# A change to a kernel

A Trainium2 kernel in raw Bass. Each change is traced through the code before it is run; then its result is given, and at the end why.

## The inputs

From the reference program:

~~~python
kernel_name = 'mk_recurrent_d2_jaxref_r4_5af280'
~~~

The reference program's inputs, by name, type and shape:

~~~text
L0_attn_x: float32 [2, 2048, 256]
L0_attn_W_Q: float32 [256, 256]
L0_attn_W_K: float32 [256, 256]
L0_attn_W_V: float32 [256, 256]
L0_attn_W_o: float32 [256, 256]
L0_ffn_centroids: float32 [8, 256]
L0_ffn_ln_g: float32 [8, 256]
L0_ffn_ln_b: float32 [8, 256]
L0_ffn_w1: float32 [8, 1024, 256]
L0_ffn_b1: float32 [8, 1024]
L0_ffn_w2: float32 [8, 256, 1024]
L0_ffn_b2: float32 [8, 256]
L1_attn_Wqkv: float32 [256, 768]
L1_attn_bqkv: float32 [768]
L1_attn_Wproj: float32 [256, 256]
L1_attn_bproj: float32 [256]
L1_ffn_norm_weight: float32 [256]
L1_ffn_gate_weight: bfloat16 [8, 256]
L1_ffn_gate_bias: bfloat16 [8]
L1_ffn_mlp1_weight: bfloat16 [8, 512, 256]
L1_ffn_mlp1_bias: bfloat16 [8, 512]
L1_ffn_mlp2_weight: bfloat16 [8, 256, 256]
L1_ffn_mlp2_bias: bfloat16 [8, 256]
~~~

## The kernel

This version passes the check below. Parts that the changes do not touch are left out, as marked.

~~~python
from contextlib import ExitStack
import numpy as np
import concourse.bass as bass
from concourse import mybir
F32 = mybir.dt.float32
BF16 = mybir.dt.bfloat16
I32 = mybir.dt.int32
U32 = mybir.dt.uint32
ALU = mybir.AluOpType
ACT = mybir.ActivationFunctionType
AX = mybir.AxisListType
P = 128
D = 256
KD = D // P
H = 16
DH = D // H
HG = 4
NG = H // HG
GW = HG * DH
S = 2048
NB = 2
TS = S // P
NT = NB * TS
NU = NG * NB
NE = 8
# ... lines 26 to 30 left out
CH = 512
CT = CH // P
NC = S // CH
NPART = 6
KR = NPART * DH
MR = 2
BIG = -1.0e30
C_ID, C_UP, C_MQ, C_ONE, C_K128, C_SLOT, C_PICK = 0, 128, 256, 384, 512, 576, 656
# ... lines 39 to 50 left out
def rotary_tables():
    inv = np.float32(1.0) / np.float32(10000.0) ** (np.arange(0, DH, 2, dtype=np.float32) / np.float32(DH))
    f = np.arange(S, dtype=np.float32)[:, None] * inv[None, :].astype(np.float32)
    row = np.arange(P) % DH
    lay = lambda a: a.astype(np.float32).T[row // 2]
    return lay(np.cos(f)), lay(np.sin(f)) * np.where(row % 2, 1, -1).astype(np.float32)[:, None]
class Core:
    def __init__(self, nc, stack):
        self.nc, self.stack, self.held = nc, stack, []
    def sb(self, name, shape, dt=F32, stack=None):
        return (stack or self.stack).enter_context(self.nc.sbuf_tensor(name, shape, dt))
    def ps(self, name, cols, dt=F32, stack=None):
        return (stack or self.stack).enter_context(self.nc.psum_tensor(name, [P, cols], dt))
    def sem(self, name):
        return self.stack.enter_context(self.nc.semaphore(name))
    def phase_sem(self, name):
        self.held.append(self.nc.alloc_semaphore(name))
        return self.held[-1]
    def end_phase(self):
        self.nc.clear_and_free_semaphores(self.held)
        self.held = []
        self.nc.all_engine_barrier()
    def dram(self, name, shape, dt=F32):
        return self.nc.dram_tensor(name, shape, dt).ap()
def bc(ap, axis, n):
    ap = ap.unsqueeze(axis)
    shape = list(ap.shape)
    shape[axis] = n
    return ap.to_broadcast(shape)
def load_constants(core, T):
# ... lines 81 to 87 stand in the diff
    zero_done = core.sem("zero_done")
    with nc.Block() as block:
        @block.sync
        def _(sp):
            sp.dma_start(T.cst[:, :], T.cst_dram).then_inc(cst_in, 16)
        @block.gpsimd
        def _(pool):
            pool.memset(T.zero[:, :], 0.0).then_inc(zero_done, 1)
        @block.vector
# ... lines 97 to 104 stand in the diff
    dve.tensor_tensor(var, bs[:, :, 2], bs[:, :, 5], ALU.add).then_inc(merged, 1)
    dve.wait_ge(merged, 6 * call + 3)
    dve.tensor_scalar(mean, mean, 0.5, None, ALU.mult).then_inc(merged, 1)
    dve.tensor_tensor(dif, dif, dif, ALU.mult).then_inc(merged, 1)
    dve.tensor_scalar(var, var, 1.0 / D, EPS, ALU.mult, ALU.add).then_inc(merged, 1)
    dve.wait_ge(merged, 6 * call + 6)
    return dve.scalar_tensor_tensor(var, dif, 0.25, var, ALU.mult, ALU.add)
def norm_project(core, T, L, x_dram, w_dram, X):
    nc = core.nc
# ... lines 114 to 116 left out
    with ExitStack() as st:
        sb = lambda n, s, d=F32: core.sb(f"a{L}_{n}", s, d, st)
        ps = lambda n, c, d=F32: core.ps(f"a{L}_{n}", c, d, st)
        sem = lambda n: core.phase_sem(f"a{L}_{n}")
        w = sb("w", [P, KD, 3 * D])
        bs = [sb(f"bs{k}", [P, NT, 6]) for k in range(2)]
# ... lines 123 to 127 left out
        xT = [sb(f"xT{u}", [P, KD, CH]) for u in range(2)]
        rest_ = [sb(f"rest{u}", [P, CH]) for u in range(2)]
        sp_ = [sb(f"sp{i}", [P, 3, CH], BF16) for i in range(NSP)]
        vs = [sb(f"vs{u}", [P, NG, 2, GW]) for u in range(2)]
        psT = [ps(f"psT{k}", CH) for k in range(KD)]
        NQ = 2 if L else 4
        NV = 2 if L else 1
# ... lines 135 to 148 left out
        hi = sem("hi")
# ... lines 150 to 172 left out
        else:
            cent = sb("cent", [P, KD, NE])
            psC = ps("psC", CH)
            scored = sem("scored")
            aff_left = sem("aff_left")
        tiles = lambda c: range(CT * c, CT * c + CT)
# ... lines 179 to 181 left out
        with nc.Block() as block:
            @block.sync
            def _(sp):
                def load_x(c):
                    sp.dma_start(X[:, CT * c:CT * c + CT, :], xd[:, CT * c:CT * c + CT, :]).then_inc(x_in[c], 16)
# ... lines 187 to 200 left out
                def store_parts(c, blk):
                    n = NBLK * c + blk
                    sp.wait_ge(low, n + 1)
                    dst = T.qk_dram[batch(c)][blk // KD][
# ... lines 205 to 230 left out
            def _(dve):
                calls = [0]
                def statistics(k, c):
# ... lines 234 to 237 left out
                    for t in tiles(c):
                        dve.bn_stats(bs[k][:, t, :], X[:, t, :]).then_inc(stat, 1)
# ... lines 240 to 243 left out
                def normalise(k, c):
                    dve.wait_ge(std_ok[k], c + 1)
                    dve.reciprocal(cols(rstd[k], c), cols(std[k], c)).then_inc(rstd_ok[k], 1)
# ... lines 247 to 276 left out
                def leave_v(c, half):
# ... lines 278 to 281 left out
                    dst = vs[n % 2][:, :, :, :].rearrange("p g t c -> p t g c")
                    src = psV[n % NV][:, :].rearrange("p (t g c) -> p t g c", t=2, g=NG)
# ... lines 284 to 328 left out
            def _(pool):
# ... lines 330 to 333 left out
                for c in range(NCK):
# ... lines 335 to 344 left out
                    if L == 0:
# ... lines 346 to 349 left out
                        lo, end = (SLOT0 + 2) * c // NE, (SLOT0 + 2) * (c + 1) // NE
# ... lines 351 to 355 left out
            def _(act):
# ... lines 357 to 374 left out
                def middle(c, blk):
# ... lines 376 to 473 left out
def scores_of_layer1(core, T):
# ... lines 475 to 477 left out
    with ExitStack() as st:
        sb = lambda n, s, d=F32: core.sb(f"r_{n}", s, d, st)
        ps = lambda n, c, d=F32: core.ps(f"r_{n}", c, d, st)
        sem = lambda n: core.phase_sem(f"r_{n}")
# ... lines 482 to 498 left out
        scored = sem("scored")
# ... lines 500 to 558 left out
def route(core, T, L):
    nc = core.nc
    NCH = L + 1
    NV = NCH * NT
    NS = (SLOT1 if L else SLOT0) + 2
    with ExitStack() as st:
        sb = lambda n, s, d=F32: core.sb(f"t{L}_{n}", s, d, st)
        ps = lambda n, c, d=F32: core.ps(f"t{L}_{n}", c, d, st)
        sem = lambda n: core.phase_sem(f"t{L}_{n}")
# ... lines 568 to 577 left out
        base = sb("base", [P, NE])
        past = sb("past", [P, NS, NE])
        eidf = sb("eidf", [P, NS])
        where = sb("where", [P, NV, NE])
# ... lines 582 to 584 left out
        psS = ps("psS", 512)
        step = sem("step")
# ... lines 587 to 593 left out
        slot = T.cst[:, C_SLOT:C_SLOT + NS]
# ... lines 595 to 678 left out
    rows = T.nf[:, v % NT, :] if L else T.X[:, v, :]
# ... lines 680 to 682 left out
def experts0(core, T):
    nc = core.nc
    with ExitStack() as st:
        sb = lambda n, s, d=F32: core.sb(f"e0_{n}", s, d, st)
        ps = lambda n, c, d=F32: core.ps(f"e0_{n}", c, d, st)
        sem = lambda n: core.phase_sem(f"e0_{n}")
# ... lines 689 to 718 left out
        NS = SLOT0
        with nc.Block() as block:
# ... lines 721 to 766 left out
            def _(act):
# ... lines 768 to 770 left out
                def affine(u, s):
# ... lines 772 to 774 left out
                    for k in range(KD):
                        a = act.activation(xT[u][:, k, :], psT[:, k * P:k * P + P], ACT.Identity,
                                           scale=gbf[:, bass.ds(e * 4 + k, 1)],
# ... lines 778 to 837 left out
def experts1(core, T):
    nc = core.nc
    with ExitStack() as st:
        sb = lambda n, s, d=F32: core.sb(f"e1_{n}", s, d, st)
        ps = lambda n, c, d=F32: core.ps(f"e1_{n}", c, d, st)
        sem = lambda n: core.phase_sem(f"e1_{n}")
        W = 2 * F1
        NPT = 3
# ... lines 846 to 851 left out
        row = sb("row", [P, P], BF16)
# ... lines 853 to 861 left out
        parts = [sb(f"parts{u}", [P, NPT, 2, F1], BF16) for u in range(2)]
        aT = sb("aT", [P, 2, NPT * F1], BF16)
        y = [sb(f"y{u}", [P, 2, D]) for u in range(2)]
        psX = [ps(f"psX{u}", 1024, BF16) for u in range(2)]
# ... lines 866 to 879 left out
        step = sem("step")
# ... lines 881 to 898 left out
        with nc.Block() as block:
# ... lines 900 to 927 left out
            def _(dve):
                dve.sem_inc(clipped, 1)
                pair = psP[:, :].rearrange("p (s f) -> p s f", s=2)
# ... lines 931 to 948 left out
            def _(act):
# ... lines 950 to 984 left out
                def body(n, u):
# ... lines 986 to 998 left out
            def _(pe):
# ... lines 1000 to 1037 left out
                def layer2(n, u):
# ... lines 1039 to 1041 left out
                    for s, e in enumerate(es):
                        dst = psY[u][:, s * D:s * D + D]
# ... lines 1044 to 1056 left out
                def body(n, u):
# ... lines 1058 to 1067 left out
def combine(core, T, L, O, x_dram, w_dram, out_dram):
    nc = core.nc
    NPAIR = NT // 2
    with ExitStack() as st:
        sb = lambda n, s, d=F32: core.sb(f"c{L}_{n}", s, d, st)
        ps = lambda n, c, d=F32: core.ps(f"c{L}_{n}", c, d, st)
        sem = lambda n: core.phase_sem(f"c{L}_{n}")
# ... lines 1075 to 1093 left out
        psS = [ps(f"psS{v}", 512) for v in range(2)]
# ... lines 1095 to 1098 left out
        step = sem("step")
# ... lines 1100 to 1109 left out
        pair = lambda ap, p: ap.rearrange("(t p) d -> p t d", p=P)[:, bass.ds(2 * p, 2), :]
# ... lines 1111 to 1117 left out
        with nc.Block() as block:
            @block.sync
            def _(sp):
# ... lines 1121 to 1125 left out
                def load(p, w4):
                    sp.wait_ge(added, p + 1)
                    sp.dma_start(x[w4][:, :, :], pair(x_dram, p)).then_inc(x_in[w4], 16)
                    sp.wait_ge(mixed, p + 1)
                    sp.dma_start(xn[w4][:, :, :], pair(T.xn_dram, p)).then_inc(x_in[w4], 16)
                def body(p, w4, left):
                    v = w4 % 2
                    sp.wait_ge(added, p + RY + 1)
                    sp.dma_start(pair(out_dram, p), r[v][:, :, :]).then_inc(out[v], 16)
# ... lines 1135 to 1153 left out
            def _(dve):
                dve.sem_inc(mixed, RY)
                dve.sem_inc(biased, 2)
                dve.sem_inc(added, RY)
                NSTEP = 3 if L else 2
                def mix(p, w4):
                    v = w4 % 2
                    va, vb, hb = va2[v], vb2[v], hb2[v]
                    def then(ins, k):
                        ins.then_inc(step, 1)
                        if k:
                            dve.wait_ge(step, NSTEP * p + k)
# ... lines 1166 to 1177 left out
                    else:
# ... lines 1179 to 1189 left out
                        dve.tensor_tensor(fo[v][:, :, :], hb[:, 0], hb[:, 1], ALU.add).then_inc(mixed, 1)
                def finish(p, w4):
# ... lines 1192 to 1194 left out
                    scores = psS[v][:, :].rearrange("p (t d) -> p t d", t=2)
                    if L:
                        dve.tensor_tensor(s0[v][:, :, :], scores, bc(bias[:, :], 1, 2), ALU.add).then_inc(biased, 1)
# ... lines 1198 to 1201 left out
                    else:
                        dve.tensor_tensor(s1[v][:, :, :], scores, g[v][:, :, :], ALU.mult).then_inc(biased, 1)
                        dve.wait_ge(biased, p + 3)
                    dve.wait_ge(out[v], uses(p, v) + 16)
                    dve.tensor_tensor(r[v][:, :, :], s1[v][:, :, :], x[w4][:, :, :], ALU.add).then_inc(added, 1)
                def body(p, w4, left):
# ... lines 1208 to 1211 left out
                if L == 0:
                    dve.wait_ge(alpha_ok, 1)
                    dve.tensor_scalar(be[:, :], al[:, :], -1.0, 1.0, ALU.mult, ALU.add).then_inc(alpha_ok, 1)
# ... lines 1215 to 1220 left out
            def _(act):
                act.sem_inc(oT_ready, 2)
                act.sem_inc(gated, 2)
# ... lines 1224 to 1226 left out
                def stage(p, v):
                    act.wait_ge(turned, p + 1)
                    src = O[:, :, :, :].rearrange("p g t c -> p g (t c)")[:, :, bass.ds(p * (2 * GW), 2 * GW)]
                    act.activation(os_[v][:, :, :].rearrange("p t (g c) -> p g t c", g=NG),
                                   src.rearrange("p g (t c) -> p g t c", t=2), ACT.Copy).then_inc(staged, 1)
                def ahead(p, v):
                    act.wait_ge(turned, p + 3)
                    act.wait_ge(product, p + 1)
                    act.copy(oT[v][:, :, :].rearrange("p t d -> p (t d)"), psT[v][:, :]).then_inc(oT_ready, 1)
# ... lines 1236 to 1238 left out
                def body(p, w4, left):
# ... lines 1240 to 1247 left out
                over_pairs(act, body)
            @block.tensor
            def _(pe):
                pe.sem_inc(turned, 2)
                pe.sem_inc(product, 2)
                pe.wait_ge(w_in, 32 if L else 16)
                def turn(p, v):
                    pe.wait_ge(staged, p + 1)
                    pe.wait_ge(oT_ready, p + 1)
                    for t in range(2):
                        for k in range(KD):
                            c = (t * KD + k) * P
                            m = pe.transpose(psT[v][:, c:c + P], os_[v][:, t, k * P:k * P + P], T.idf)
                    m.then_inc(turned, 1)
                def body(p, w4, left):
                    v = w4 % 2
                    if left >= 1:
                        turn(p + 1, 1 - v)
                    pe.wait_ge(oT_ready, p + 3)
                    pe.wait_ge(biased, p + 1)
                    for t in range(2):
                        for k in range(KD):
                            m = pe.matmul(psS[v][:, t * D:t * D + D], oT[v][:, t, k * P:k * P + P], w[:, k, :],
                                          start=(k == 0), stop=(k == KD - 1))
                    m.then_inc(product, 1)
# ... lines 1273 to 1290 stand in the diff
    return CT * c * (c + 1) // 2 + j
# ... lines 1292 to 1392 stand in the diff
        taken = sem("taken")
# ... lines 1394 to 1458 stand in the diff
                        for v in todo[:4]:
                            scatter_tile(T, L, pool, v, scattered)
                        del todo[:4]
                stage(0)
                stage(1)
                if L:
                    pool.wait_ge(T.cleared[1], 16)
                else:
                    pool.dma_start(T.sorted_dram[1].rearrange("(s p) d -> p s d", p=P),
                                   bc(T.zero[:, 0:D // 2].bitcast(BF16), 1, SLOT1 + 2)).then_inc(T.cleared[1], 16)
                for m in range(NU):
# ... lines 1470 to 1528 stand in the diff
                                    pe.wait_ge(staged, m + 3)
                            a = first_col(c, j)
                            for h in range(HG):
                                x = pe.matmul(psV[32 * h:32 * h + 32, a:CH], va[par][:, j, h, :],
                                              pr[:, (HG * g + h) % NPB, a:CH],
                                              start=(j == 0), stop=(j == CT * c + CT - 1))
                            x.then_inc(valued, 1)
# ... lines 1536 to 1619 stand in the diff
    with ExitStack() as stack:
        core = Core(nc, stack)
        class T:
            pass
        T.cst_dram, T.cos_dram, T.sin_dram = ins["cst"], ins["cos"], ins["sin"]
        T.cent_dram, T.w1_dram, T.w2_dram = ins["cent"], ins["w1"], ins["w2"]
        T.gb0_dram, T.b1_dram, T.b2_dram = ins["gb0"], ins["b1"], ins["b2"]
        T.wqks_dram, T.bqk_dram, T.bv_dram = ins["wqks1"], ins["bqk"], ins["bv"]
        T.bproj_dram = ins["bproj"]
        T.nw_dram, T.gw_dram, T.gb_dram = ins["nw"], ins["gw"], ins["gb"]
        T.m1_dram, T.m2_dram, T.mb1_dram, T.mb2_dram = ins["m1"], ins["m2"], ins["mb1"], ins["mb2"]
        T.qk_dram = [[core.dram(f"qk{b}{i}", [3, D, S], BF16) for i in range(2)] for b in range(NB)]
        T.v_dram = core.dram("v", [NU, P, TS, GW])
        T.xn_dram = core.dram("xn", [NT * P, D])
        x1_dram = core.dram("x1", [NT * P, D])
        T.sorted_dram = [core.dram("sorted0", [(SLOT0 + 2) * P, D]), core.dram("sorted1", [(SLOT1 + 2) * P, D], BF16)]
        T.result_dram = [core.dram("result0", [SLOT0 * P, D]), core.dram("result1", [SLOT1 * P, D])]
        load_constants(core, T)
        T.w1_in = core.sem("w1_in")
        T.w2_in = core.sem("w2_in")
        T.cleared = [core.sem("cleared0"), core.sem("cleared1")]
        T.aff = core.sb("aff", [P, NT, NE])
        T.pos = core.sb("pos", [P, 2 * NT], U32)
        T.eid = core.sb("eid", [P, SLOT1 + 2], I32)
        T.top = core.sb("top", [P, 2, NT])
# ... lines 1645 to 1652 left out
        with ExitStack() as st:
            O = core.sb("O0", [P, NG, NT, GW], F32, st)
            attention(core, T, 0, O)
            combine(core, T, 0, O, ins["x"], ins["wo0"], x1_dram)
        with ExitStack() as st:
# ... lines 1658 to 1664 left out
            O = core.sb("O1", [P, NG, NT, GW], F32, st)
# ... lines 1666 to 1668 left out
def kernel(**inputs):
# ... lines 1670 to 1708 left out
    feed, ins = {}, {}
    for name, v in arrays.items():
        v = _np.ascontiguousarray(v)
        feed["in_" + name] = v
        ins[name] = nc.dram_tensor("in_" + name, v.shape, _mybir.dt.from_np(v.dtype), kind="ExternalInput").ap()
# ... lines 1714 to 1717 left out
~~~

## The check

Each version is built for the chip and then run in the instruction-level simulator with its race detector on. The run must end, and the outputs must be finite and agree with the reference within bounds. A version can fail by a data race, a semaphore race, a deadlock, NaN or inf, wrong values, a read of memory that it has not written, or a refusal by the build. The simulator fills memory that was never written with NaN and refuses most reads of bytes that still belong to an earlier tile. The race detector takes semaphore waits and drains, with what follows from them, as order. Queue order serves between TensorE's matmuls and transposes, except in the row-tile case below; on another engine it does not order a compute instruction's write after an earlier compute instruction's read, whatever the distance. It also counts as data races, when nothing orders them, two engines on one PSUM bank and 32-partition quadrant, reads included; two matmuls from different row tiles of one tiling mode into one bank and quadrant; and two Pool instructions in which different Q7 cores both read or both write the same 16 partitions, the cores being counted from each operand's start partition. A wait on an engine's compute instruction covers its earlier compute instructions. Most reads of SBUF or PSUM bytes last written under another tensor's name are refused, padding included.

## Change 1, to the kernel above

~~~diff
--- before.py
+++ after.py
@@ -81,7 +81,8 @@
     nc = core.nc
     T.cst = core.sb("cst", [P, C_COLS])
     T.idb = core.sb("idb", [P, P], BF16)
-    T.mask = core.sb("mask", [P, CH], BF16)
+    T.half_id = core.sb("half_id", [P, 2, P], BF16)
+    T.half_mask = core.sb("half_mask", [P, 2, P], BF16)
     T.zero = core.sb("zero", [P, D])
     T.idf = T.cst[:, C_ID:C_ID + P]
     cst_in = core.sem("cst_in")
@@ -97,8 +98,11 @@
         def _(dve):
             dve.wait_ge(cst_in, 16)
             dve.tensor_copy(T.idb[:, :], T.idf)
-            dve.memset(T.mask[:, 0:CH - P], 0.0)
-            dve.tensor_copy(T.mask[:, CH - P:CH], T.cst[:, C_MQ:C_MQ + P])
+            for part in range(2):
+                rows = lambda a: slice(64 * (a ^ part), 64 * (a ^ part) + 64)
+                for a in range(2):
+                    dve.tensor_copy(T.half_id[64 * a:64 * a + 64, part, :], T.cst[rows(a), C_ID:C_ID + P])
+                    dve.tensor_copy(T.half_mask[64 * a:64 * a + 64, part, :], T.cst[rows(a), C_MQ:C_MQ + P])
 def merge_stats(dve, bs, mean, dif, var, merged, call):
     dve.tensor_tensor(mean, bs[:, :, 1], bs[:, :, 4], ALU.add).then_inc(merged, 1)
     dve.tensor_tensor(dif, bs[:, :, 1], bs[:, :, 4], ALU.subtract).then_inc(merged, 1)
@@ -1273,18 +1277,17 @@
                 turn(0, 0)
                 over_pairs(pe, body)
         core.end_phase()
-def unit_maxima():
-    return [(c, i4, h, kc) for c in range(NC) for i4 in range(CT) for h in range(HG) for kc in range(c + 1)]
-def piece_tiles(c, i4, h, kc):
-    return min(CT, CT * (c - kc) + i4 + 1)
-PIECES = unit_maxima()
+RS = 3
+RM = 2
+PAIRS = HG // 2
+NPB = 16
+AHEAD_AT = HG * 75
+PIECES = [(c, i4, p, kc) for c in range(NC) for i4 in range(CT) for p in range(PAIRS) for kc in range(c + 1)]
 NPIECE = len(PIECES)
-NSCORE = sum(CT * (c + 1) * HG for c in range(NC))
-NGROUP = NSCORE // HG
-AHEAD = [n for n in range(NPIECE) if sum(piece_tiles(*p) for p in PIECES[:n]) >= HG * 58][0]
-RING = 3
-PSTRIDE = -(-NPIECE // RING) * RING
-piece_count = lambda k: PSTRIDE - NPIECE + 1 if k == NPIECE - 1 else 1
+NGROUP = sum(CT * (c + 1) for c in range(NC))
+def piece_tiles(c, i4, p, kc):
+    return 2 * min(CT, CT * (c - kc) + i4 + 1)
+AHEAD = [n for n in range(NPIECE) if sum(piece_tiles(*p) for p in PIECES[:n]) >= AHEAD_AT][0]
 def chunk_end(c):
     return sum(p[0] <= c for p in PIECES)
 def group_number(c, j):
@@ -1292,101 +1295,114 @@
 def maxima_steps(which, lo, hi):
     out = []
     for n in range(lo, hi):
-        out.append(("max", which) + (n,) + PIECES[n])
+        out.append(("max", which) + PIECES[n])
         if n + 1 == chunk_end(PIECES[n][0]):
             out.append(("negate", which, PIECES[n][0]))
     return out
 def attention_plan(kind):
     if kind == "first":
-        return maxima_steps(1, 0, chunk_end(0)) + [("lift", 1, 0, 0), ("lift", 1, 0, 1)]
-    scores = [("score", 0, c, j, h) for c in range(NC) for j in range(CT * (c + 1)) for h in range(HG)]
-    tiles = [min(CT, CT * (s[2] + 1) - s[3]) for s in scores]
-    at = [sum(tiles[:n]) for n in range(NSCORE + 1)]
-    beside = [[] for _ in scores]
+        return maxima_steps(1, 0, chunk_end(1)) + [("lift", 1, 0), ("lift", 1, 1)]
+    halves = [(c, j) for c in range(NC) for j in range(CT * (c + 1))]
+    width = [HG * min(CT, CT * (c + 1) - j) for c, j in halves]
+    at = [sum(width[:n]) for n in range(NGROUP + 1)]
+    beside = [[] for _ in halves]
+    middle = [[] for _ in halves]
     def spread(steps, lo, hi):
-        weight = [piece_tiles(*s[3:]) if s[0] == "max" else 0 if s[0] == "negate" else 1 for s in steps]
+        weight = [piece_tiles(*s[2:]) if s[0] == "max" else 0 for s in steps]
         total, gone = sum(weight), 0
         for s, w in zip(steps, weight):
-            where = lo + (hi - lo) * gone / total
-            slot = max(n for n in range(NSCORE) if at[n] <= where)
+            where = lo + (hi - lo) * (gone + w / 2) / total
+            slot = max(n for n in range(NGROUP) if at[n] <= where)
             beside[slot].append(s)
             if s[0] == "negate":
-                beside[slot + 3].append(("lift", s[1], s[2], 0))
-                beside[slot + 5].append(("lift", s[1], s[2], 1))
+                middle[min(slot // 2 * 2 + 2 + slot % 2 * 2, NGROUP - 2)].append(("lift",) + s[1:])
             gone += w
     if kind == "head":
-        for c in range(1, NC):
-            begin = lambda c: HG * CT * c * (c + 1) // 2
-            spread(maxima_steps(0, chunk_end(c - 1), chunk_end(c)), at[begin(c - 1)], at[begin(c) - 6])
+        spread(maxima_steps(0, chunk_end(1), chunk_end(2)), 0, HG * 22)
+        spread(maxima_steps(0, chunk_end(2), NPIECE), HG * 22, HG * 60)
     else:
-        spread(maxima_steps(0, AHEAD, NPIECE), 0, HG * 70)
+        spread(maxima_steps(0, AHEAD, NPIECE), 0, HG * 60)
     if kind != "tail":
-        spread(maxima_steps(1, 0, AHEAD), HG * (79 if kind == "head" else 71), HG * 133)
-    places = [(), (3,), (1, 3), (1, 3, 3), (0, 1, 2, 3), (0, 1, 2, 3, 3), (0, 0, 1, 2, 3, 3)]
+        spread(maxima_steps(1, 0, AHEAD), HG * 60, HG * 134)
     plan = []
-    for n in range(0, NSCORE, HG):
-        _, _, c, j, _ = scores[n]
-        others = [x for b in beside[n:n + HG] for x in b]
-        place = places[len(others)] if len(others) < len(places) else \
-            [(HG + 1) * k // len(others) for k in range(len(others))]
-        for h in range(HG):
-            plan.append(scores[n + h])
-            plan += [x for x, p in zip(others, place) if p == h]
-        if j:
-            plan.append(("value", 0, c, j - 1))
-        elif c:
-            plan += [("value", 0, c - 1, CT * c - 1), ("take", 0, c - 1)]
-        elif kind != "head":
-            plan += [("value", -1, NC - 1, CT * NC - 1), ("take", -1, NC - 1)]
-        plan += [x for x, p in zip(others, place) if p == HG]
-        if j == 2 and (c or kind != "head"):
-            plan.append(("finish", 0, c - 1) if c else ("finish", -1, NC - 1))
+    for n in range(0, NGROUP, 2):
+        c, j = halves[n]
+        end = []
+        for v in range(2):
+            others = beside[n + v]
+            cut = (len(others) + 1) // 2
+            plan += [("scores", c, j + v, 0)] + others[:cut] + [("scores", c, j + v, 2)] + others[cut:]
+            if v == 0:
+                if j:
+                    last = [(0, c, j - 2)]
+                elif c:
+                    last = [(0, c - 1, CT * c - 2)]
+                else:
+                    last = [] if kind == "head" else [(-1, NC - 1, CT * NC - 2)]
+                for w, cc, jj in last:
+                    plan += [("value", w, cc, jj), ("value", w, cc, jj + 1)]
+                    if cc != c or w:
+                        end.append(("take", w, cc))
+                plan += middle[n]
+                if j == 2 and (c or kind != "head"):
+                    plan.append(("finish", 0, c - 1) if c else ("finish", -1, NC - 1))
+        plan += end
     if kind == "tail":
-        plan += [("value", 0, NC - 1, CT * NC - 1), ("take", 0, NC - 1), ("finish", 0, NC - 1)]
+        c = NC - 1
+        plan += [("value", 0, c, CT * NC - 2), ("value", 0, c, CT * NC - 1), ("take", 0, c), ("finish", 0, c)]
     return plan
 class Plan:
     def __init__(self, kind):
-        self.steps, self.bank = [], 0
-        self.last_use = {}
+        self.steps, self.score_slot = [], {}
+        ns = nm = 0
         for s in attention_plan(kind):
-            self.steps.append((s, self.bank))
-            if s[0] == "lift":
-                self.last_use["lift", s[1], s[2]] = self.bank
-            self.bank += s[0] in ("lift", "finish")
+            self.steps.append((s, nm if s[0] in ("max", "finish", "negate") else ns))
+            if s[0] == "scores":
+                for h in range(s[3], s[3] + 2):
+                    self.score_slot[s[1], s[2], h] = ns
+                    ns += 1
+            ns += s[0] == "lift"
+            nm += s[0] in ("max", "finish")
+        self.last_s, self.last_m = ns - 1, nm - 1
+        self.scores, self.maxima = -(-ns // RS) * RS, -(-nm // RM) * RM
+    def fills_s(self, slot):
+        return self.scores - self.last_s if slot == self.last_s else 1
+    def fills_m(self, slot):
+        return self.maxima - self.last_m if slot == self.last_m else 1
 def attention(core, T, L, O):
     nc = core.nc
     first, head, body, tail = (Plan(k) for k in ("first", "head", "body", "tail"))
+    plan_of = lambda m: head if m == 0 else tail if m == NU - 1 else body
+    before_s = lambda m: first.scores + (head.scores + (m - 1) * body.scores if m else 0)
     with ExitStack() as st:
         sb = lambda n, s, d=F32: core.sb(f"s{L}_{n}", s, d, st)
         ps = lambda n, c, d=F32: core.ps(f"s{L}_{n}", c, d, st)
         sem = lambda n: core.phase_sem(f"s{L}_{n}")
         raw = [sb(f"raw{u}", [P, TS, GW]) for u in range(2)]
         va = [sb(f"va{u}", [P, TS, HG, 32]) for u in range(2)]
-        qT = [sb(f"qT{u}", [P, HG, S], BF16) for u in range(2)]
-        kT = [sb(f"kT{u}", [P, HG, S], BF16) for u in range(2)]
-        NPB = 8
+        qX = [sb(f"qX{u}", [P, PAIRS, S], BF16) for u in range(2)]
+        kX = [sb(f"kX{u}", [P, PAIRS, S], BF16) for u in range(2)]
+        qY = [sb(f"qY{u}", [P, PAIRS, S], BF16) for u in range(2)]
+        kY = [sb(f"kY{u}", [P, PAIRS, S], BF16) for u in range(2)]
         pr = sb("pr", [P, NPB, CH])
-        masked = [sb(f"masked{i}", [P, CH], BF16) for i in range(2)]
         piece = sb("piece", [P, CT, HG, NC])
         nm = sb("nm", [P, CT, HG])
-        nmp = sb("nmp", [P, CT, HG, MR], BF16)
+        nmp = sb("nmp", [P, CT, 2, PAIRS, MR], BF16)
+        rows = [sb(f"rows{u}", [HG * MR, CH], BF16) for u in range(2)]
         osb = sb("osb", [P, CH])
         rcp = sb("rcp", [P, CT, HG])
-        psM = [ps(f"psM{i}", CH) for i in range(RING)]
-        psS = [ps(f"psS{i}", CH) for i in range(RING)]
+        psM = [ps(f"psM{i}", 2 * CH) for i in range(RM)]
+        psS = [ps(f"psS{i}", CH) for i in range(RS)]
         psV = ps("psV", CH)
-        psX = ps("psX", 512)
-        psXb = psX[:, :].bitcast(BF16)
         loaded = [sem(f"loaded{u}") for u in range(2)]
         stack_in = [sem(f"stack_in{u}") for u in range(2)]
         pad_ok = sem("pad_ok")
         staged = sem("staged")
-        bank_full = sem("bank_full")
-        bank_free = sem("bank_free")
         rowscores = sem("rowscores")
         reduced = sem("reduced")
         row_max = sem("row_max")
         max_split = sem("max_split")
+        lift_in = sem("lift_in")
         scored = sem("scored")
         exped = sem("exped")
         valued = sem("valued")
@@ -1394,65 +1410,91 @@
         rcp_ok = sem("rcp_ok")
         scattered = sem("scattered")
         cut = sem("cut")
-        held = sem("held")
         O2 = O[:, :, :, :].rearrange("p n t c -> p (n t c)")
-        QPART = (0, 0, 1, 0, 1, 2)
-        KPART = (0, 1, 0, 2, 1, 0)
-        STACK = 16 * 2 * NPART
+        MAIN = ((0, 0), (0, 1), (1, 0), (1, 1))
+        MINOR = ((0, 2), (2, 0))
+        SIDE = (slice(0, 64), slice(64, P))
+        YROWS = len(MINOR) * DH
+        SMALL = (slice(0, YROWS + MR), slice(64, 64 + YROWS + MR))
+        MAXROW = (YROWS, 64 + YROWS)
+        STACK = 16 * 2 * 2 * NPART
+        LIFT = 16 * HG
         def segments(eng, emit):
-            emit(first, -1, 1, 0, None)
-            emit(head, 0, 0, first.bank, first)
-            base = first.bank + head.bank
+            emit(first, -1, 1, 0, 0)
+            emit(head, 0, 0, first.scores, first.maxima)
+            bs, bm = first.scores + head.scores, first.maxima + head.maxima
             with eng.Fori(0, NU // 2 - 1) as i:
-                emit(body, 2 * i + 1, 1, 2 * body.bank * i + base, head)
-                emit(body, 2 * i + 2, 0, 2 * body.bank * i + base + body.bank, body)
-            emit(tail, NU - 1, 1, base + (NU - 2) * body.bank, body)
-        def lifted(plan, before, c, bank0):
-            if ("lift", 0, c) in plan.last_use:
-                return bank0 + plan.last_use["lift", 0, c] + 2
-            plans = (head, body) if before is head else (before,)
-            return bank0 - min(x.bank - x.last_use["lift", 1, c] for x in plans) + 2
+                emit(body, 2 * i + 1, 1, 2 * body.scores * i + bs, 2 * body.maxima * i + bm)
+                emit(body, 2 * i + 2, 0, 2 * body.scores * i + bs + body.scores,
+                     2 * body.maxima * i + bm + body.maxima)
+            emit(tail, NU - 1, 1, bs + (NU - 2) * body.scores, bm + (NU - 2) * body.maxima)
         def first_col(c, j):
             return max(0, j - CT * c) * P
         with nc.Block() as block:
             @block.sync
             def _(sp):
-                for m in range(NU):
+                def load_unit(m):
                     u = m % 2
                     if m >= 2:
-                        sp.wait_ge(scored, NSCORE * (m - 1))
-                    for which, dst, parts in ((0, qT, QPART), (1, kT, KPART)):
-                        for i, part in enumerate(parts):
-                            src = T.qk_dram[m % NB][which][part, m // NB * GW:m // NB * GW + GW, :]
-                            sp.dma_start(dst[u][i * DH:i * DH + DH, :, :],
-                                         src.rearrange("(h d) t -> d h t", h=HG)).then_inc(stack_in[u], 16)
+                        sp.wait_ge(valued, NGROUP * (m - 1) + 4)
+                    for which, big, small in ((0, qX, qY), (1, kX, kY)):
+                        src = T.qk_dram[m % NB][which]
+                        for dst, table in ((big, MAIN), (small, MINOR)):
+                            for i, parts in enumerate(table):
+                                for a in range(2):
+                                    r = 64 * a + i * DH
+                                    heads = src[parts[which], m // NB * GW:m // NB * GW + GW, :]                                        .rearrange("(b a d) t -> a d b t", a=2, d=DH)[a]
+                                    sp.dma_start(dst[u][r:r + DH, :, :], heads).then_inc(stack_in[u], 16)
                     sp.wait_ge(staged, m + 1)
                     sp.dma_start(raw[u][:, :, :], T.v_dram[m]).then_inc(loaded[u], 16)
+                def lift(plan, n, base):
+                    for step, slot in plan.steps:
+                        if step[0] != "lift":
+                            continue
+                        _, which, c = step
+                        m = n + which
+                        sp.wait_ge(exped, base + slot + plan.fills_s(slot) + RS)
+                        for h in range(HG):
+                            a, row = h % 2, h % 2 * HG + h // 2 * MR
+                            sp.dma_start(qY[m % 2][MAXROW[a]:MAXROW[a] + MR, h // 2, c * CH:c * CH + CH],
+                                         rows[c % 2][row:row + MR, :]).then_inc(lift_in, 16)
+                sp.sem_inc(lift_in, 2 * LIFT)
+                load_unit(0)
+                load_unit(1)
+                lift(first, -1, 0)
+                for m in range(NU):
+                    if 1 <= m < NU - 1:
+                        load_unit(m + 1)
+                    lift(plan_of(m), m, before_s(m))
+                sp.wait_ge(lift_in, LIFT * (NU * NC + 2))
             @block.gpsimd
             def _(pool):
                 pool.sem_inc(staged, 2)
+                pads = [0]
+                def pad(ins):
+                    pads[0] += 1
+                    ins.then_inc(pad_ok, 1)
+                    pool.wait_ge(pad_ok, pads[0])
                 for u in range(2):
-                    pool.memset(va[u][:, :, :, DH:32], 0.0).then_inc(pad_ok, 1)
-                    pool.wait_ge(pad_ok, 2 * u + 1)
-                    pool.memset(kT[u][KR:KR + MR, :, :], 1.0).then_inc(pad_ok, 1)
-                    pool.wait_ge(pad_ok, 2 * u + 2)
-                for u in range(2):
-                    pool.memset(va[u][:, :, :, DH:DH + 1], 1.0).then_inc(pad_ok, 1)
-                pool.wait_ge(pad_ok, 6)
+                    for a in range(2):
+                        pad(pool.memset(kY[u][MAXROW[a]:MAXROW[a] + MR, :, :], 1.0))
+                    pad(pool.memset(va[u][:, :, :, DH:32], 0.0))
+                    pad(pool.memset(va[u][:, :, :, DH:DH + 1], 1.0))
                 fill = pool.to_reg(0.0)
                 todo = list(range(2 * NT)) if L else []
                 def stage(m):
                     u = m % 2
                     pool.wait_ge(loaded[u], 16 * (m // 2) + 16)
-                    pool.wait_ge(valued, NGROUP * (m - 1) + 2 if m >= 2 else 2)
+                    if m >= 2:
+                        pool.wait_ge(valued, NGROUP * (m - 1) + 4)
                     pool.tensor_copy(va[u][:, :, :, 0:DH], raw[u][:, :, :].rearrange("p t (h d) -> p t h d", h=HG))\
                         .then_inc(staged, 1)
                 def cut_chunk(m, c):
                     for j in range(CT * c, CT * (c + 1)):
-                        g = group_number(c, j)
-                        lo = HG * g % NPB
+                        lo = HG * group_number(c, j) % NPB
                         a = first_col(c, j)
-                        pool.wait_ge(exped, NSCORE * m + HG * (g + 1) + RING)
+                        slot = plan_of(m).score_slot[c, j, HG - 1]
+                        pool.wait_ge(exped, before_s(m) + slot + plan_of(m).fills_s(slot) + RS)
                         block_ = pr[:, lo:lo + HG, a:a + P]
                         pool.affine_select(block_, block_, [[0, HG], [1, P]], ALU.is_ge, fill, 0, -1)\
                             .then_inc(cut, 1)
@@ -1470,59 +1512,69 @@
                     cut_chunk(m, 0)
                     if 1 <= m < NU - 1:
                         stage(m + 1)
-                    cut_chunk(m, 1)
-                    cut_chunk(m, 2)
-                    cut_chunk(m, 3)
+                    for c in range(1, NC):
+                        cut_chunk(m, c)
                 if L:
                     pool.wait_ge(scattered, 16 * 2 * NT)
             @block.tensor
             def _(pe):
-                pe.sem_inc(valued, 2)
-                pe.wait_ge(pad_ok, 6)
-                def emit(plan, n, u, bank0, before):
-                    for step, bank in plan.steps:
+                pe.sem_inc(valued, 4)
+                pe.wait_ge(pad_ok, 8)
+                def emit(plan, n, u, base_s, base_m):
+                    for step, slot in plan.steps:
                         kind, which = step[0], step[1]
                         par = (u + which) % 2
                         m = n + which
                         if kind == "max":
-                            _, _, k, c, i4, h, kc = step
-                            if k == 0:
+                            _, _, c, i4, p, kc = step
+                            if (c, i4, p, kc) == (0, 0, 0, 0):
                                 pe.wait_ge(stack_in[par], STACK // 2 * (m - par) + STACK)
-                            pe.wait_ge(reduced, PSTRIDE * m + k + 1)
+                            pe.wait_ge(reduced, base_m + slot + 1)
+                            bank = [psM[slot % RM][:, a * CH:a * CH + CH] for a in range(2)]
                             i = CT * c + i4
-                            w = P * piece_tiles(c, i4, h, kc)
-                            x = pe.matmul(psM[k % RING][:, 0:w], qT[par][0:KR, h, i * P:i * P + P],
-                                          kT[par][0:KR, h, kc * CH:kc * CH + w], start=True, stop=True)
-                            x.then_inc(rowscores, piece_count(k))
+                            w = P * piece_tiles(c, i4, p, kc) // 2
+                            for a in range(2):
+                                x = pe.matmul(bank[a][:, 0:w], qX[par][SIDE[a], p, i * P:i * P + P],
+                                              kX[par][SIDE[a], p, kc * CH:kc * CH + w], start=True, stop=(kc < c))
+                            if kc == c:
+                                for part in range(2):
+                                    for a in range(2):
+                                        x = pe.matmul(bank[a][:, w - P:w], T.half_id[SIDE[a], part, :],
+                                                      T.half_mask[SIDE[a], part, :], start=False, stop=(part == 1))
+                            x.then_inc(rowscores, plan.fills_m(slot))
                         elif kind == "lift":
-                            _, _, c, pair = step
-                            if pair == 0:
-                                pe.wait_ge(max_split, NC * m + c + 1)
-                            pe.wait_ge(bank_free, bank0 + bank + 1)
-                            for hh in range(2):
-                                for i4 in range(CT):
-                                    x = pe.transpose(psXb[KR:KR + MR, hh * CH + i4 * P:hh * CH + i4 * P + P],
-                                                     nmp[:, i4, 2 * pair + hh, :], T.idb[:, :])
-                            x.then_inc(bank_full, 1)
-                        elif kind == "score":
-                            _, _, c, j, h = step
-                            k = HG * group_number(c, j) + h
-                            if j == 0 and h == 0:
-                                pe.wait_ge(bank_free, lifted(plan, before, c, bank0))
-                            pe.wait_ge(exped, NSCORE * m + (k + 1 if k else RING))
-                            dst = psS[k % RING]
+                            _, _, c = step
+                            pe.wait_ge(max_split, NC * m + c + 1)
+                            pe.wait_ge(exped, base_s + slot + 1)
+                            dst = psS[slot % RS][:, :].bitcast(BF16)
+                            for i4 in range(CT):
+                                x = pe.transpose(dst[0:HG * MR, i4 * P:i4 * P + P],
+                                                 nmp[:, i4, :, :, :].rearrange("p a b r -> p (a b r)"), T.idb[:, :])
+                            x.then_inc(scored, plan.fills_s(slot))
+                        elif kind == "scores":
+                            _, c, j, h0 = step
+                            m, par = n, u
+                            if j == 0 and h0 == 0:
+                                pe.wait_ge(lift_in, LIFT * (NC * m + c + 3))
                             a = first_col(c, j)
-                            x = pe.matmul(dst[:, a:CH], kT[par][0:KR + MR, h, j * P:j * P + P],
-                                          qT[par][0:KR + MR, h, c * CH + a:c * CH + CH],
-                                          start=True, stop=True)
-                            x.then_inc(scored, 1)
+                            keys, queries = slice(j * P, j * P + P), slice(c * CH + a, c * CH + CH)
+                            for opens, side, kk, qq in ((True, SIDE, kX, qX), (False, SMALL, kY, qY)):
+                                for i in range(2):
+                                    k = slot + i
+                                    if opens:
+                                        pe.wait_ge(exped, base_s + k + 1)
+                                    x = pe.matmul(psS[k % RS][:, a:CH], kk[par][side[i], h0 // 2, keys],
+                                                  qq[par][side[i], h0 // 2, queries], start=opens, stop=not opens)
+                                    if not opens:
+                                        x.then_inc(scored, plan.fills_s(k))
                         elif kind == "value":
                             _, _, c, j = step
                             g = group_number(c, j)
                             if j >= CT * c:
                                 pe.wait_ge(cut, TS * m + j + 1)
                             else:
-                                pe.wait_ge(exped, NSCORE * m + HG * (g + 1) + RING)
+                                last = plan.score_slot[c, j, HG - 1]
+                                pe.wait_ge(exped, base_s + last + plan.fills_s(last) + RS)
                             if j == 0:
                                 pe.wait_ge(taken, NC * m + c + 1)
                                 if c == 0:
@@ -1536,84 +1588,79 @@
                         elif kind == "finish":
                             _, _, c = step
                             pe.wait_ge(taken, NC * m + c + 2)
-                            pe.wait_ge(bank_free, bank0 + bank + 1)
+                            pe.wait_ge(reduced, base_m + slot + 1)
                             for i4 in range(CT):
-                                x = pe.transpose(psX[:, i4 * P:i4 * P + P], osb[:, i4 * P:i4 * P + P], T.idf)
-                            x.then_inc(bank_full, 1)
+                                x = pe.transpose(psM[slot % RM][:, i4 * P:i4 * P + P], osb[:, i4 * P:i4 * P + P],
+                                                 T.idf)
+                            x.then_inc(rowscores, plan.fills_m(slot))
                 segments(pe, emit)
             @block.scalar
             def _(act):
-                act.sem_inc(exped, RING)
+                act.sem_inc(exped, RS)
                 act.sem_inc(taken, 1)
-                def emit(plan, n, u, bank0, before):
-                    for step, bank in plan.steps:
+                def emit(plan, n, u, base_s, base_m):
+                    for step, slot in plan.steps:
                         kind, which = step[0], step[1]
-                        par = (u + which) % 2
                         m = n + which
                         if kind == "lift":
-                            _, _, c, pair = step
-                            act.wait_ge(bank_full, bank0 + bank + 1)
-                            act.copy(qT[par][KR:KR + MR, 2 * pair:2 * pair + 2, c * CH:c * CH + CH],
-                                     psXb[KR:KR + MR, :].rearrange("p (h q) -> p h q", h=2)).then_inc(bank_free, 1)
+                            _, _, c = step
+                            act.wait_ge(scored, base_s + slot + 1)
+                            act.wait_ge(lift_in, LIFT * (NC * m + c + 1))
+                            act.copy(rows[c % 2][:, :], psS[slot % RS][:, :].bitcast(BF16)[0:HG * MR, 0:CH])\
+                                .then_inc(exped, plan.fills_s(slot))
                         elif kind == "take":
                             _, _, c = step
-                            act.wait_ge(valued, NGROUP * m + group_number(c, CT * (c + 1)) + 2)
+                            act.wait_ge(valued, NGROUP * m + group_number(c, CT * (c + 1)) + 4)
                             act.copy(osb[:, :], psV[:, :]).then_inc(taken, 1)
-                        elif kind == "score":
-                            _, _, c, j, h = step
+                        elif kind == "scores":
+                            _, c, j, h0 = step
                             g = group_number(c, j)
-                            k = HG * g + h
                             a = first_col(c, j)
-                            act.wait_ge(scored, NSCORE * m + k + 1)
-                            if h == 0:
-                                act.wait_ge(valued, NGROUP * m + g + 1)
-                            act.activation(pr[:, k % NPB, a:CH], psS[k % RING][:, a:CH],
-                                           ACT.Exp, scale=float(DH) ** -0.5).then_inc(exped, 1)
+                            for i in range(2):
+                                k = slot + i
+                                act.wait_ge(scored, base_s + k + 1)
+                                if h0 + i == 0:
+                                    act.wait_ge(valued, NGROUP * n + g + 1)
+                                act.activation(pr[:, (HG * g + h0 + i) % NPB, a:CH], psS[k % RS][:, a:CH],
+                                               ACT.Exp, scale=float(DH) ** -0.5).then_inc(exped, plan.fills_s(k))
                 segments(act, emit)
             @block.vector
             def _(dve):
-                dve.sem_inc(bank_free, 1)
-                dve.sem_inc(reduced, RING)
-                def emit(plan, n, u, bank0, before):
-                    for step, bank in plan.steps:
+                dve.sem_inc(reduced, RM)
+                def emit(plan, n, u, base_s, base_m):
+                    for step, slot in plan.steps:
                         kind, which = step[0], step[1]
-                        par = (u + which) % 2
                         m = n + which
                         if kind == "max":
-                            _, _, k, c, i4, h, kc = step
-                            dve.wait_ge(rowscores, PSTRIDE * m + k + 1)
-                            w = P * piece_tiles(c, i4, h, kc)
-                            if kc < c:
-                                dve.tensor_reduce(piece[:, i4, h, kc:kc + 1], psM[k % RING][:, 0:w], AX.X, ALU.max,
-                                                  negate=True).then_inc(reduced, piece_count(k))
-                            else:
-                                dve.wait_ge(reduced, PSTRIDE * m + k - 1 + RING)
-                                dve.sem_inc(held, 1)
-                                dve.tensor_tensor_reduce(masked[k % 2][:, 0:w], psM[k % RING][:, 0:w],
-                                                         T.mask[:, CH - w:CH], -1.0, -BIG, ALU.add, ALU.min,
-                                                         piece[:, i4, h, kc:kc + 1])\
-                                    .then_inc(reduced, piece_count(k))
+                            _, _, c, i4, p, kc = step
+                            dve.wait_ge(rowscores, base_m + slot + 1)
+                            w = P * piece_tiles(c, i4, p, kc) // 2
+                            dve.tensor_reduce(piece[:, i4, 2 * p:2 * p + 2, kc],
+                                              psM[slot % RM][:, :].rearrange("p (a k) -> p a k", a=2)[:, :, 0:w],
+                                              AX.X, ALU.max, negate=True).then_inc(reduced, plan.fills_m(slot))
                         elif kind == "negate":
                             _, _, c = step
                             g = NC * m + c
-                            dve.wait_ge(reduced, PSTRIDE * m + chunk_end(c) + RING)
+                            last = slot - 1
+                            dve.wait_ge(reduced, base_m + last + plan.fills_m(last) + RM)
                             dve.tensor_reduce(nm[:, :, :], piece[:, :, :, 0:c + 1], AX.X, ALU.min)\
                                 .then_inc(row_max, 1)
                             dve.wait_ge(row_max, 2 * g + 1)
-                            dve.tensor_copy(nmp[:, :, :, 0], nm[:, :, :]).then_inc(row_max, 1)
+                            nm_ = nm[:, :, :].rearrange("p t (b a) -> p t a b", a=2)
+                            dve.tensor_copy(nmp[:, :, :, :, 0], nm_).then_inc(row_max, 1)
                             dve.wait_ge(row_max, 2 * g + 2)
-                            dve.tensor_tensor(nmp[:, :, :, 1], nm[:, :, :], nmp[:, :, :, 0], ALU.subtract)\
+                            dve.tensor_tensor(nmp[:, :, :, :, 1], nm_, nmp[:, :, :, :, 0], ALU.subtract)\
                                 .then_inc(max_split, 1)
                         elif kind == "finish":
                             _, _, c = step
-                            dve.wait_ge(bank_full, bank0 + bank + 1)
-                            view = psX[:, :].rearrange("p (t h w) -> p t h w", t=CT, h=HG)
+                            dve.wait_ge(rowscores, base_m + slot + 1)
+                            view = psM[slot % RM][:, 0:CH].rearrange("p (t h w) -> p t h w", t=CT, h=HG)
                             dve.reciprocal(rcp[:, :, :], view[:, :, :, DH]).then_inc(rcp_ok, 1)
                             dve.wait_ge(rcp_ok, NC * m + c + 1)
                             dst = O2[:, bass.ds(m * (TS * GW) + c * CT * GW, CT * GW)]
                             dve.tensor_tensor(dst.rearrange("p (t h d) -> p t h d", t=CT, h=HG),
                                               view[:, :, :, 0:DH], bc(rcp[:, :, :], 3, DH), ALU.mult)\
-                                .then_inc(bank_free, 1)
+                                .then_inc(reduced, plan.fills_m(slot))
                 segments(dve, emit)
         core.end_phase()
 def build(nc, ins, out):
~~~

### Trace

1. Diff, hunk by hunk.
- load_constants: `T.mask` gives way to `T.half_id` and `T.half_mask`, each [P, 2, P] BF16, with eight half-partition copies.
- Plan code: `RS = 3`, `RM = 2`, `PAIRS = 2`, `NPB = 16`. Pieces cover head pairs, and slots split into score slots and maxima slots.
- `attention_plan`: "first" now covers chunks 0 and 1. Scores and values go in pairs of groups.
- Buffers: `qX/kX/qY/kY`, `rows`, `nmp` [P, CT, 2, PAIRS, MR], `psM` 2 x 2 banks, `psS` 3, `psV` 1. `psX` and `masked` go, and semaphore `lift_in` comes.
- sync: 24 loads per unit, and lift DMAs from `rows` to `qY`.
- gpsimd: pads on `kY` and `va`, plus the `cut` waits.
- tensor, scalar, vector: new slot counts, a mask added by matmul, and lifts through `psS`.

2. Constants. For `part` 0 the rows of side `a` hold the identity and mask of that side; for `part` 1 they hold those of the other side. Summing both products over K = 64 gives the whole 128-row mask on each side. Both halves are written before use in `load_constants`. The mask matmuls use `start=False` over columns `w - P:w`, inside the columns just opened with `start=True`. This closes.

3. PSUM. 2 x 1024 fp32 is four banks, plus 3 and 1 makes eight, the capacity. Could the two row tiles meet in a bank? `bank[a]` keeps side 0 in the first bank and side 1 in the second, and the mask matmuls keep the same side. Score matmuls for `i = 0, 1` go to `psS[k % 3]` and `psS[(k+1) % 3]`, which differ. Reuse by the other side goes through `exped`. This closes.

4. Loads. `MAIN` fills 4 x 16 = 64 rows per side of `qX/kX`. `MINOR` fills rows 0-31 and 64-95 of `qY/kY`. The rows 32-33 and 96-97 come from `pad(...)` in `kY` and from the lift DMAs in `qY`. The six part pairs equal the old `QPART/KPART` set. Per unit there are 2 x 6 x 2 = 24 DMAs x 16 = 384 = `STACK`. The head index is 2b+a, matching `h // 2` and `h % 2`. This closes.

5. SBUF. The stacks stay at 64 KiB, `pr` grows by 16 KiB, and `masked` and `rows` cancel at 2 KiB. The full total needs declarations that are left out, so no refusal can be shown.

6. Value ring. `pr` has 16 slots, four groups. ACT for group g waits `NGROUP * n + g + 1` with `valued` preset to 4, so group g-4 is consumed. PE issues values j-2 and j-1 after the scores of j, and the scores of j+1 need only j-3. No cycle appears.

7. Plan counts. Tiles per chunk are 64c + 40: 40, 104, 168, 232, cumulative 40, 144, 312, 544. `AHEAD_AT` = 300 lies in chunk 2, one piece before its end (304). So plans carry lifts 0 and 1 of the next unit, and lifts 2 and 3 of their own. In head, chunk 2 is spread up to 88 while its scores begin at 144; chunk 3 is spread up to 240 while its scores begin at 312. No deadlock is seen.

8. DVE buffers. `piece` is read by the negate's reduce, and `dve.wait_ge(row_max, 2 * g + 1)` follows before any later write. `nm` is read last by the subtract; the next negate waits `reduced` for a later max instruction, and that covers it. Both close.

9. `nmp` against PE. It is one buffer. DVE writes it in each negate, PE reads it in each lift. What keeps negate c+1 behind lift c? In the steady plans a max matmul of chunk c+1 issued after lift c carries that order through `rowscores`. The "first" plan is `maxima_steps(1, 0, chunk_end(1)) + [("lift", 1, 0), ("lift", 1, 1)]`. Expanded: max of chunk 0 (8 pieces), negate 0, max of chunk 1 (16 pieces), negate 1, lift 0, lift 1.

10. The same by engine.
- DVE: negate 0 writes `nmp` and raises `max_split` to 1. It then does the 16 reductions, waits `reduced` on its own last reduction, and writes `nmp` again in negate 1.
- PE: after its 16 chunk-1 pieces it reaches lift 0, with `pe.wait_ge(max_split, NC * m + c + 1)` = 1 (m = 0, c = 0) and `pe.wait_ge(exped, base_s + slot + 1)` = 1, already met by the preset `RS`.

The last `rowscores` increment DVE needs precedes lift 0 in PE order, so it does not cover lift 0. Nothing PE waits for there keeps DVE from `dve.tensor_copy(nmp[:, :, :, :, 0], nm_)` of negate 1. The read `nmp[:, i4, :, :, :]` in lift 0 and that write are unordered. If the write lands first, chunk 0 is lifted with chunk 1's maxima. This is a data race on SBUF, present in the wait graph on every schedule.

11. Next, `lift_in`. Each lift issues 4 DMAs, +64, on one semaphore. SP issues lift 1 after waiting only on `exped`, not on lift 0's completion. The scores of chunk 0 wait `LIFT * 3` = 192 with preset 128, so increments of lift 1 can stand in for those of lift 0. The Trainium skill's DMA page warns of exactly this when DMAs in flight share one semaphore. That is a semaphore race as well, reached at head's first scores, after the whole "first" segment.

12. `rows[c % 2]`: ACT waits `LIFT * (NC * m + c + 1)`, which in count covers lift i-2 but has the same ambiguity, since lift i-1 may be in flight. It adds to the second fault.

13. Lift layout. `(a b r)` gives row a*4 + b*2 + r, and the DMA reads `h % 2 * HG + h // 2 * MR`, the same row. The transpose output is bf16 at even counts from partition 0, matching the input dtype. This closes.

14. Finish. The transposes use bank 0 of a `psM` slot after `reduced`, and DVE returns the slot with the last `tensor_tensor`. `osb` is guarded by `taken` before the read. For its rewrite, a later value increment on PE covers the finish transposes. This closes.

15. Ranking. The `nmp` conflict between negate 1 and lift 0 comes first, in the opening segment. The shared `lift_in` count follows at the first scores. Wrong values would only be a consequence of either. The forecast is a data race on `nmp`, with the semaphore race as the nearest alternative.

Verdict before the run: it fails with a data race (chance of passing: 4 in 100).

### Result

The version failed with a data race.

~~~text
RaceCondition: Single-core race (core 0)
WRITE(s0_nmp) without proper synchronization with prior op READ(s0_nmp) which is PE instruction #1259, but this WRITE is only synchronized with PE instructions through #1258.
Prior Instruction I-3220 :  PE Matmult wait:S[s0_exped]>=1 out=[dt.bfloat16@s0_psS0_set:[[1024, 8], [1, 128]]] in=[dt.bfloat16@idb_set:[[128, 128], [1, 128]], dt.bfloat16@s0_nmp_set:[[32, 128], [1, 8]]] start_tensor_calc=True stop_tensor_calc=True is_transpose=True tile_size=(128, 32) tile_position=(0, 0) 
Current Instruction I-11113 : DVE TensorCopy wait:S[s0_row_max]>=3 out=[dt.bfloat16@s0_nmp_set:[[32, 128], [2, 16]]] in=[dt.float32@s0_nm_set:[[16, 128], [4, 4], [1, 2], [2, 2]]]  update:S[s0_row_max]++1
~~~

## Trying a fix

Steps 9 and 10 found it: DVE TensorCopy I-11113 (negate 1) overwrites s0_nmp, read by PE #1259, lift 0, while ordered only through #1258. Two nmp buffers suit every plan, head's group 20 included. Step 11's lift_in count and the tail's rcp reuse need waits.

~~~diff
--- before.py
+++ after.py
@@ -1388,5 +1388,5 @@
         piece = sb("piece", [P, CT, HG, NC])
         nm = sb("nm", [P, CT, HG])
-        nmp = sb("nmp", [P, CT, 2, PAIRS, MR], BF16)
+        nmp = [sb(f"nmp{i}", [P, CT, 2, PAIRS, MR], BF16) for i in range(2)]
         rows = [sb(f"rows{u}", [HG * MR, CH], BF16) for u in range(2)]
         osb = sb("osb", [P, CH])
@@ -1455,4 +1455,5 @@
                         m = n + which
                         sp.wait_ge(exped, base + slot + plan.fills_s(slot) + RS)
+                        sp.wait_ge(lift_in, LIFT * (NC * m + c + 2))
                         for h in range(HG):
                             a, row = h % 2, h % 2 * HG + h // 2 * MR
@@ -1550,5 +1551,6 @@
                             for i4 in range(CT):
                                 x = pe.transpose(dst[0:HG * MR, i4 * P:i4 * P + P],
-                                                 nmp[:, i4, :, :, :].rearrange("p a b r -> p (a b r)"), T.idb[:, :])
+                                                 nmp[c % 2][:, i4, :, :, :].rearrange("p a b r -> p (a b r)"),
+                                                 T.idb[:, :])
                             x.then_inc(scored, plan.fills_s(slot))
                         elif kind == "scores":
@@ -1648,11 +1650,12 @@
                             dve.wait_ge(row_max, 2 * g + 1)
                             nm_ = nm[:, :, :].rearrange("p t (b a) -> p t a b", a=2)
-                            dve.tensor_copy(nmp[:, :, :, :, 0], nm_).then_inc(row_max, 1)
+                            dve.tensor_copy(nmp[c % 2][:, :, :, :, 0], nm_).then_inc(row_max, 1)
                             dve.wait_ge(row_max, 2 * g + 2)
-                            dve.tensor_tensor(nmp[:, :, :, :, 1], nm_, nmp[:, :, :, :, 0], ALU.subtract)\
+                            dve.tensor_tensor(nmp[c % 2][:, :, :, :, 1], nm_, nmp[c % 2][:, :, :, :, 0], ALU.subtract)\
                                 .then_inc(max_split, 1)
                         elif kind == "finish":
                             _, _, c = step
                             dve.wait_ge(rowscores, base_m + slot + 1)
+                            dve.wait_ge(reduced, base_m + slot + RM)
                             view = psM[slot % RM][:, 0:CH].rearrange("p (t h w) -> p t h w", t=CT, h=HG)
                             dve.reciprocal(rcp[:, :, :], view[:, :, :, DH]).then_inc(rcp_ok, 1)
~~~

Each `nmp` buffer is rewritten only after maxima that PE issued behind its previous lift. The SP wait counts all earlier lifts, so a later DMA cannot stand in for them. The DVE wait orders the tail's last reciprocal behind the preceding finish's read of `rcp`. All three counts are reachable; 64 more bytes per partition should fit. The main risk is another fault in the large rewrite that the first error hid, perhaps in left-out code. Chance of passing: 72 in 100.

The patched version passed the check.

The patch cures the reported race: the check passed, though the patched version was not run on a chip. The patch adds two waits, so the "three counts" of the try are two. The pass does not show that the SP or the DVE wait was needed, as no run tested a hunk alone. The SP wait gives up overlap: a lift's DMAs are issued only after all earlier lifts' have landed. The DVE wait holds each finish's reciprocal for all earlier `reduced` slots. The printed code shows no further place to mend.

## Why change 1 failed

The deciding rule, from the stated check, is that a wait on an engine's compute instruction covers its earlier compute instructions and none later. Before the change, "first" ended with the lifts of chunk 0, so the maxima that the next negate waits for all stood behind those lifts on PE. The change put chunk 1's maxima and negate ahead of lift 0.

On the chip the Trainium skill's architecture overview calls unsynchronised access to the same memory a real hazard. A late read would lift chunk 1's maxima as chunk 0's. How often that would occur was not run.

The trace in hindsight. Steps 9 and 10 decided it. Step 9 is false in one place: its sentence on the steady plans does not hold where one unit's chunk 3 meets the next unit's chunk 0. In head and body, negate 3 falls in `beside[18]` (tile 240), so lift 3 goes to `middle[20]`, while the next unit's negate 0 (about tile 279) falls in `beside[20]`, which is emitted before `middle[20]`. With one `nmp`, that negate 0 could overwrite what lift 3 has yet to read (by the code, not run); `nmp[c % 2]` keeps the two apart.

Step 11's doubt is real by the code but was not run alone: preset 128, one lift adds 64, the scores wait 192, and lift 1's DMAs can help to fill that count. In the patched version SP waits for `LIFT * (NC * m + c + 2)`, all earlier lifts included, before it issues the next. The same wait settles step 12's doubt about `rows`.

Step 14 never tested `rcp`, so its "This closes" about the finish claims too much. In the tail, finish 2 and finish 3 are consecutive maxima slots, and PE's `reduced` wait covers only the slot two back. The old single `psX` bank, handed on through `bank_free`, had ordered successive finishes. After the change the reciprocal could rewrite `rcp` while unordered with its last read (not run alone); the wait on `reduced` before it removes that.

Step 5 rested on left-out declarations. The total is settled by the patched version, which passed with 64 more bytes per partition in `nmp`.

To carry over. When a plan moves a consumer behind a later producer step, as lift 0 behind the maxima of chunk 1, list for each single buffer the last instruction the rewriting engine has waited for, and check that the read comes no later than it. For a DMA semaphore that two successive batches may fill, check that the later batch's increments are ordered after the wait, or after the increments that the wait counts.
